# A change to a kernel

A Trainium2 kernel in raw Bass. Each change is traced through the code before it is run; then its result is given, and at the end why.

## The inputs

From the reference program:

~~~python
kernel_name = 'mk_vit_tower_d1_tok_img768_r4_859951'
~~~

The reference program's inputs, by name, type and shape:

~~~text
x: float32 [16, 3, 112, 112]
L0_tok_conv_w: float32 [192, 3, 16, 16]
L0_tok_conv_b: float32 [192]
L0_tok_pos_table: float32 [1024, 192]
L0_attn_W_Q: float32 [12, 192, 64]
L0_attn_b_Q: float32 [12, 64]
L0_attn_W_K: float32 [12, 192, 64]
L0_attn_b_K: float32 [12, 64]
L0_attn_W_V: float32 [12, 192, 64]
L0_attn_b_V: float32 [12, 64]
L0_attn_W_O: float32 [12, 64, 192]
L0_attn_b_O: float32 [192]
L0_ffn_gate_w: float32 [8, 192]
L0_ffn_w13: float32 [8, 1024, 192]
L0_ffn_w2: float32 [8, 192, 512]
L0_ffn_norm_w: float32 [8, 192]
~~~

## The kernel

This version passes the check below. Parts that the changes do not touch are left out, as marked.

~~~python
from contextlib import ExitStack
import numpy as np
import concourse.bass as bass
from concourse import mybir
IMAGES, CHANNELS, SIDE, PATCH = 16, 3, 112, 16
PER_SIDE = SIDE // PATCH
TOK = PER_SIDE * PER_SIDE
D = 192
DA, DR = 128, 64
HEADS, DH = 12, 64
QKV = HEADS * DH
HP = HEADS // 2
EXPERTS, TOPK, HID = 8, 2, 512
N = IMAGES * TOK
CAP = -(-5 * TOPK * N // (4 * EXPERTS))
GRID = 32
PT = 2 * TOK
PAIRS = IMAGES // 2
PH = 4
SLOT = 64
EVEN = TOK + 1
KC = CHANNELS * PATCH * PATCH // 128
STRIDE = 256
EROWS = (CAP + 1) // 2
EC = 2 * EROWS
# ... lines 26 to 31 stand in the diff
FAR = float(1 << 20)
# ... lines 33 to 39 stand in the diff
    parts = nc.dram_tensor("parts", [TOPK * N + EXPERTS * STRIDE, D], f32, kind="Internal").ap()
    with ExitStack() as ctx:
        def sb(name, shape, dt=f32):
            return ctx.enter_context(nc.sbuf_tensor(name, shape, dt))
        def sem(name):
            return ctx.enter_context(nc.semaphore(name))
# ... lines 46 to 50 left out
        ident = columns[:, 0:128]
# ... lines 52 to 55 left out
        eno = rowwise[:, 3 * D:3 * D + TOPK * EXPERTS].rearrange("q (k e) -> q k e", k=TOPK)
        tno = rowwise[:, 3 * D + TOPK * EXPERTS:].rearrange("q (p k c) -> q p k c", k=TOPK, c=2)
        earlier = sb("earlier", [PT, PT], bf16)
        ones = sb("ones", [PT, PT], bf16)
# ... lines 60 to 63 left out
        gatec = sb("gatec", [D // 2, 2, EXPERTS])
# ... lines 65 to 86 left out
        h2T = sb("h2T", [D // 2, 2, PT])
# ... lines 88 to 90 left out
        scale2 = sb("scale2", [PT, PH, 2])
        shift2 = sb("shift2", [PT, PH, 2])
        bscale = sb("bscale", [PT, PH, 2])
        row = sb("row", [PT, 2, TOPK, XW])
# ... lines 95 to 113 stand in the diff
        raw13 = [raw[:, j * RAW:(j + 1) * RAW] for j in range(2)]
        wsp = wqkv[:].rearrange("q w s c n -> q (w s c n)")[:, 0:8 * W13].rearrange("q (j s c n) -> q j s c n", j=2, s=2, c=2)
        cwe = sb("cwe", [EROWS, EXPERTS, 2])
        toke = sb("toke", [EROWS, EXPERTS, 2], u32)
        zeA = sb("zeA", [128, 2, 2, EC], f32r)
        zeR = sb("zeR", [128, 2, EC], f32r)
        tokens_row = sb("tokens_row", [EROWS, N])
        member = sb("member", [EROWS, len(ONCHIP), N], f32r)
        yo = sb("yo", [EROWS, len(ONCHIP), 2, D], f32r)
        xflat = xp[:].rearrange("p a c t -> p (a c t)")
        w2s = xflat[:, 0:2 * JT * D].rearrange("p (j t d) -> p j t d", j=2, t=JT)
        xe = xflat[:, 2 * JT * D:2 * JT * D + 4 * XW].rearrange("p (j r d) -> p j r d", j=2, r=2)
# ... lines 126 to 131 left out
        ps = ctx.enter_context(nc.psum_tensor("ps", [128, 8, 512], f32))
# ... lines 133 to 138 left out
        ld_e = [sem(f"ld_e{j}") for j in range(2)]
        y_zeroed, all_zeroed, filler_ready = (sem(x) for x in ("y_zeroed", "all_zeroed", "filler_ready"))
        conv_done, yt_done, v_done, qk_done = (sem(x) for x in ("conv_done", "yt_done", "v_done", "qk_done"))
        s_done, pt_done, z_done, wo_done = (sem(x) for x in ("s_done", "pt_done", "z_done", "wo_done"))
        h2t_done, lg_done, before_done = (sem(x) for x in ("h2t_done", "lg_done", "before_done"))
        h_ready, mv_ready, rstd_ready, y_ready, hb_ready = (sem(x) for x in ("h_ready", "mv_ready", "rstd_ready", "y_ready", "hb_ready"))
        yhi_ready, ylo_ready, v_ready, q_ready = (sem(x) for x in ("yhi_ready", "ylo_ready", "v_ready", "q_ready"))
        k_ready, whi_ready, wlo_ready = (sem(x) for x in ("k_ready", "whi_ready", "wlo_ready"))
        sm_ready, exp_ready, p_ready = (sem(x) for x in ("sm_ready", "exp_ready", "p_ready"))
        pt_ready, z_ready = (sem(x) for x in ("pt_ready", "z_ready"))
        h2_ready, mv2_ready, scale2_ready, index_ready = (sem(x) for x in ("h2_ready", "mv2_ready", "scale2_ready", "index_ready"))
        h2T_ready, row_ready, bscale_ready = (sem(x) for x in ("h2T_ready", "row_ready", "bscale_ready"))
        bvx_ready, bo_done, bo_ready = (sem(x) for x in ("bvx_ready", "bo_done", "bo_ready"))
        both_ready, gap_ready, ratio_ready = (sem(x) for x in ("both_ready", "gap_ready", "ratio_ready"))
        before_read, slot_ready, seen_ready, base_ready = (sem(x) for x in ("before_read", "slot_ready", "seen_ready", "base_ready"))
        scattered = [[sem(f"scattered{a}{k}") for k in range(TOPK)] for a in range(2)]
        dve_seq, pool_seq = sem("dve_seq"), sem("pool_seq")
        et_done, gu_done, down_done = sem("et_done"), sem("gu_done"), sem("down_done")
# ... lines 157 to 163 stand in the diff
        CA = KC // 2
        FIRST, LAST = range(PH), range(PH, PAIRS)
        EARLY = PH + 2
        block = ctx.enter_context(nc.Block())
        def conv_bank(p):
# ... lines 169 to 177 stand in the diff
            return (s + PH + 1,) if -1 <= s < 3 else ()
        def quarter(t, b):
            n = PAIRS // QUARTERS
            return t[b * n * PT:(b + 1) * n * PT, :].rearrange("(p q) d -> q p d", q=PT)
        def quarter_of(t, b):
            n = PAIRS // QUARTERS
# ... lines 184 to 193 left out
        def _(sp):
            def load_w13(e, j):
                sp.dma_start(raw13[j], w13[e]).then_inc(ld_w[j], 16)
            def load_w2(e, j):
                sp.dma_start(w2s[:, j], w2[e]).then_inc(ld_d[j], 16)
            def load_slots(e, j):
                sp.dma_start(xe[:, j], slots[bass.ds(e * STRIDE, STRIDE), :].rearrange("(p two) d -> p two d", two=2)).then_inc(ld_e[j], 16)
# ... lines 201 to 203 left out
            for p in FIRST[1:]:
                sp.dma_start(xp[:, p], patches[p]).then_inc(ld_x[p], 16)
            for p in FIRST:
                if p < 3:
                    sp.dma_start(raw[:, p * 2 * QKV:(p + 1) * 2 * QKV], w_qkv[p]).then_inc(ld_qkv[p], 16)
                sp.wait_ge(conv_done, p + 1)
                sp.dma_start(xp[:, p], patches[PH + p]).then_inc(ld_x[p], 16)
            sp.dma_start(wo[:], w_o).then_inc(ld_wo, 16)
            for e in range(EXPERTS):
                sp.dma_start(slots[e * STRIDE:(e + 1) * STRIDE, :], blank[e * STRIDE:(e + 1) * STRIDE, :]).then_inc(zeroed, 16)
            sp.dma_start(parts[0:TOPK * N, :].rearrange("(q n) d -> q (n d)", q=LAID), zeros).then_inc(zeroed, 16)
            sp.wait_ge(wlo_ready, 3)
            for j in range(2):
                load_w13(j, j)
            sp.wait_ge(conv_done, PAIRS)
# ... lines 219 to 237 stand in the diff
            sp.wait_ge(down_done, 2 * (EXPERTS - 2))
            load_w2(EXPERTS - 1, 1)
            all_sent(sp)
            for b in range(PARTS):
                for k in range(TOPK):
                    load_part(sp, k, b)
            for b in range(QUARTERS):
                sp.wait_ge(out_ready, b + 1)
                sp.dma_start(quarter(out, b), quarter_of(base, b)).then_inc(stored, 16)
            sp.wait_ge(stored, 16 * QUARTERS)
        @block.tensor
        def _(pe):
            mm = nc.tensor.matmul
            def conv(p):
# ... lines 252 to 256 left out
                for c in range(KC):
                    if p == 0 and c % CA == 0:
                        pe.wait_ge(ld_conv[c // CA], 16)
                    last = mm(ps[0:PT, conv_bank(p), 0:D], xp[:, p % PH, c, :], convw[:, c, :], start=(c == 0), stop=(c == KC - 1))
# ... lines 261 to 328 left out
            def transpose_p(p):
                pe.wait_ge(p_ready, p + 1)
                pe.wait_ge(v_ready, p + 1)
                for hp in range(HP):
                    last = nc.tensor.transpose(ps[:, 2 + hp // 3, (hp % 3) * 128:(hp % 3 + 1) * 128],
                                               prob[:, p % 2, 2 * hp:2 * hp + 2].rearrange("p a t -> p (a t)"), ident[:])
                last.then_inc(pt_done, 1)
            def outputs(p):
# ... lines 337 to 339 left out
                for hp in range(HP):
                    for i in range(2):
                        r = slice(SLOT * i, SLOT * (i + 1))
                        for a in range(2):
                            hd = 2 * hp + a
                            last = mm(ps[DH * a:DH * (a + 1), 4 + i, hp * TOK:(hp + 1) * TOK], v[r, p % PH, DH * hd:DH * (hd + 1)], probT[r, hp, a, :],
                                      start=True, stop=True)
                last.then_inc(z_done, 1)
            def project(p):
# ... lines 349 to 351 left out
                pe.wait_ge(h_ready, PAIRS)
                for c in range(HP):
                    last = mm(ps[0:PT, 6, 0:D], zs[:, p % 2, c, :], wo[:, c, :], start=(c == 0), stop=(c == HP - 1))
                last.then_inc(wo_done, 1)
            def transpose_h2(p):
                pe.wait_ge(h2_ready, p + 1)
                for c in range(2):
                    last = nc.tensor.transpose(ps[0:D // 2, 6, 256 + c * PT:256 + (c + 1) * PT], h2[:, p % PH, c * D // 2:(c + 1) * D // 2], ident[0:PT, 0:PT])
# ... lines 360 to 378 stand in the diff
                pe.wait_ge(h_ready, PH)
                for c in range(HP):
                    mm(ps[0:PT, 7, 0:D], bvx[:, c, :], wo[:, c, :], start=(c == 0), stop=(c == HP - 1))
                for c in range(2):
                    last = mm(ps[0:D // 2, 7, 256:256 + EXPERTS], mean[:], gatew[:, c, :], start=(c == 0), stop=(c == 1))
                last.then_inc(bo_done, 1)
            def keep_busy(n, bank):
                for _ in range(n):
                    mm(ps[:, bank, :], filler[:, 0:128], filler[:], start=True, stop=True)
# ... lines 388 to 404 left out
            for s in STEPS:
# ... lines 406 to 421 left out
                if s == PH - 2:
                    transpose_y(PAIRS - 1)
                if in_pairs(s):
                    outputs(s)
                if in_pairs(s - 1):
                    transpose_h2(s - 1)
                if in_pairs(s - 2):
# ... lines 429 to 436 stand in the diff
            def transpose_x(e, j):
                for r in range(2):
                    c = r * EROWS
                    nc.tensor.transpose(ps[:, j, c:c + EROWS], xe[0:EROWS, j, r, 0:DA], ident[0:EROWS, 0:EROWS])
                    last = nc.tensor.transpose(ps[0:DR, j, EC + c:EC + c + EROWS], xe[0:EROWS, j, r, DA:D], ident[0:EROWS, 0:EROWS])
                last.then_inc(et_done, 1)
            def gate_up(e):
                j = e % 2
                pe.wait_ge(zehi_ready, e + 1)
                pe.wait_ge(elo_ready, e + 1)
                for jt in range(JT):
                    if e >= 1:
                        pe.wait_ge(hT_ready, JT * (e - 1) + jt + 1)
                    for u in range(2):
# ... lines 451 to 454 left out
                        if jt == 0 and u == 0:
                            pe.wait_ge(zelo_ready, e + 1)
                        mm(o, wsp[:, j, 0, 0, w], zeA[:, j, 1, :], start=False, stop=False)
                        mm(o, wsp[:, j, 0, 1, w], zeR[:, j, :], start=False, stop=False)
                        last = mm(o, wsp[:, j, 1, 1, w], zeR[:, j, :], start=False, stop=True)
                    last.then_inc(gu_done, 1)
            def down(e):
# ... lines 462 to 464 left out
                for r in range(2):
                    if (e - 1, r) in ONCHIP:
                        pe.wait_ge(yolo_ready, ONCHIP.index((e - 1, r)) + 1)
                    elif e >= 1:
                        pe.wait_ge(ye_ready, 2 * (e - 1) + r + 1)
                    for jt in range(JT):
# ... lines 471 to 480 stand in the diff
                if i == 0:
                    pe.wait_ge(zelo_ready, EXPERTS)
                    pe.wait_ge(hT_ready, JT * (EXPERTS - 1) + 2)
                for p in range(PAIRS):
                    o = ps[0:PT, p // 2, (p % 2) * D:(p % 2 + 1) * D]
                    mm(o, member[:, i, p * PT:(p + 1) * PT], yo[:, i, 0, :], start=(i == 0 and p % 2 == 0), stop=False)
                    last = mm(o, member[:, i, p * PT:(p + 1) * PT], yo[:, i, 1, :], start=False, stop=(i == len(ONCHIP) - 1 and p % 2 == 1))
                    if i == len(ONCHIP) - 1 and p % 2:
                        last.then_inc(combined, 1)
            gate_up(0)
            for e in range(EXPERTS - 2):
                gate_up(e + 1)
                pe.wait_ge(ld_e[e % 2], 16 * (e // 2 + 2))
                pe.wait_ge(zelo_ready, e + 1)
# ... lines 495 to 504 left out
        def _(act):
            A = nc.scalar.activation
# ... lines 507 to 533 left out
            def weigh_second(p):
                act.wait_ge(gap_ready, p + 1)
                if p >= 2:
                    act.wait_ge(bscale_ready, p - 1)
                act.wait_ge(scale2_ready, p + 1)
                A(ratio[:, p % 2:p % 2 + 1], gap[:, p % 2:p % 2 + 1], ACT.Exp, scale=scale2[:, p % PH, 0:1]).then_inc(ratio_ready, 1)
# ... lines 540 to 552 left out
            def rows(p):
                act.wait_ge(scale2_ready, p + 1)
                if p == 0:
                    act.wait_ge(ld_rowwise, 16)
                if p >= 2:
                    for k in range(TOPK):
                        act.wait_ge(scattered[p % 2][k], 16 * (p // 2))
                A(row[:, p % 2, :, 0:D], h2[:, p % PH, None, :].to_broadcast([PT, TOPK, D]), ACT.Identity, scale=scale2[:, p % PH, 1:2],
                  bias=shift2[:, p % PH, 1:2])
                A(row[:, p % 2, :, D + 1:D + 3], tno[:, p], ACT.Copy).then_inc(row_ready, 1)
            def transposed_h2(p):
                act.wait_ge(h2t_done, p + 1)
                if p >= 1:
                    act.wait_ge(lg_done, p)
                A(h2T[:], ps[0:D // 2, 6, 256:256 + 2 * PT].rearrange("q (c t) -> q c t", c=2), ACT.Copy).then_inc(h2T_ready, 1)
            def bases_of(p):
                act.wait_ge(bscale_ready, p + 1)
                A(base[:, p, :], h2[:, p % PH, :], ACT.Identity, scale=bscale[:, p % PH, 0:1], bias=bscale[:, p % PH, 1:2]).then_inc(base_ready, 1)
            def split_hi(e, c):
                j = e % 2
                if c == 0:
                    act.wait_ge(ld_w[j], 16 * (e // 2 + 1))
                A(wsp[:, j, 0, c, :], raw13[j][:, c * W13:(c + 1) * W13], ACT.Copy).then_inc(ehi_ready, 1)
# ... lines 576 to 580 left out
            y_hi(2)
            y_hi(3)
            split_qkv(2)
            act.wait_ge(ld_columns, 16)
# ... lines 585 to 599 stand in the diff
                    values(s + 1)
                if s == PH - 2:
# ... lines 602 to 620 stand in the diff
                A(zeA[:, j, 0, :], ps[:, j, 0:EC], ACT.Copy, scale=raw13[j][:, 2 * W13:2 * W13 + 1])
                A(zeR[0:DR, j, :], ps[0:DR, j, EC:2 * EC], ACT.Copy, scale=raw13[j][0:DR, 2 * W13 + 1:2 * W13 + 2]).then_inc(zehi_ready, 1)
            def silu(e, jt):
                act.wait_ge(gu_done, JT * e + jt + 1)
                if e >= 1:
                    act.wait_ge(hT_ready, JT * (e - 1) + jt + 1)
                A(sg[:, jt, :], ps[:, 2 + jt, 0:EC], ACT.Silu).then_inc(sg_ready, 1)
            def weigh(e):
                j = e % 2
                act.wait_ge(toke_ready, e + 1)
                for r in range(2):
                    act.wait_ge(down_done, 2 * e + r + 1)
                    if (e, r) in ONCHIP:
                        A(yo[:, ONCHIP.index((e, r)), 0, :], ps[0:EROWS, 6 + r, 0:D], ACT.Copy, scale=cwe[:, e, r:r + 1]).then_inc(yohi_ready, 1)
# ... lines 635 to 637 left out
                    A(ye[0:EROWS, j, r, :], ps[0:EROWS, 6 + r, 0:D], ACT.Copy, scale=cwe[:, e, r:r + 1]).then_inc(ye_ready, 1)
# ... lines 639 to 641 left out
                silu(0, jt)
            for e in range(EXPERTS - 2):
                for jt in range(JT):
                    silu(e + 1, jt)
# ... lines 646 to 651 stand in the diff
                silu(EXPERTS - 1, jt)
            weigh(EXPERTS - 1)
        @block.gpsimd
        def _(pool):
            P = nc.gpsimd
            P.memset(filler[:], 0.0).then_inc(filler_ready, 1)
            P.memset(mhalf[:], -0.5)
            P.memset(yA[:].bitcast(f32), 0.0)
            P.memset(yR[:].bitcast(f32), 0.0).then_inc(y_zeroed, 1)
            P.memset(qT[:], 0.0)
# ... lines 662 to 678 left out
            def scales2(p):
                nonlocal n
                a, q = p % 2, p % PH
                pool.wait_ge(mv2_ready, p + 1)
                P.tensor_scalar(ve2[:, a, 0:1], mv2[:, a, 1:2], 1.0, LN_EPS, ALU.mult, ALU.add).then_inc(pool_seq, 1)
                P.tensor_scalar(ve2[:, a, 1:2], mv2[:, a, 1:2], RMS_GAIN, RMS_BIAS, ALU.mult, ALU.add).then_inc(pool_seq, 1)
                P.tensor_scalar(shift2[:, q, 0:1], mv2[:, a, 0:1], -1.0, 0.0, ALU.mult, ALU.add).then_inc(pool_seq, 1)
                pool.wait_ge(pool_seq, n + 3)
                P.tensor_tensor(scale2[:, q, :], ve2[:, a, :], mhalf[:], ALU.pow).then_inc(pool_seq, 1)
                n += 4
                pool.wait_ge(pool_seq, n)
                P.tensor_tensor(shift2[:, q, 1:2], shift2[:, q, 0:1], scale2[:, q, 1:2], ALU.mult).then_inc(scale2_ready, 1)
            def biased(p):
                pool.wait_ge(y_ready, p + 1)
                pool.wait_ge(bo_ready, 1)
                P.tensor_tensor(h[:, p, :], h[:, p, :], bo[:], ALU.add).then_inc(hb_ready, 1)
            def scatter(p):
                pool.wait_ge(row_ready, p + 1)
                pool.wait_ge(slot_ready, p + 1)
                if p == 0:
                    pool.wait_ge(zeroed, 16 * (EXPERTS + 1))
                for k in range(TOPK):
                    P.indirect_dma_start(slots, bass.IndirectOffsetOnAxis(slot[:, p % PH, k:k + 1], 0), row[:, p % 2, k, :], None,
# ... lines 702 to 719 stand in the diff
                        continue
                    pool.wait_ge(toke_ready, e + 1)
                    pool.wait_ge(ye_ready, 2 * e + r + 1)
                    P.indirect_dma_start(parts, bass.IndirectOffsetOnAxis(toke[:, e, r:r + 1], 0), ye[0:EROWS, e % 2, r, :], None,
                                         bounds_check=TOPK * N + EXPERTS * STRIDE - 1, oob_is_err=True).then_inc(sent[e % 2][r], 16)
        @block.vector
        def _(dve):
            V = nc.vector
            n = 0
            def mark(ins):
                nonlocal n
                n += 1
                ins.then_inc(dve_seq, 1)
                return n
            def then(ins):
                dve.wait_ge(dve_seq, mark(ins))
# ... lines 736 to 746 left out
            def y_lo(p):
                dve.wait_ge(yhi_ready, p + 1)
                q, bank = p % PH, yt_bank(p)
                def two(t):
# ... lines 751 to 760 left out
            def soften(p):
# ... lines 762 to 765 left out
                then(V.reduce_max(largest, masked, AX.X))
                if p >= 2:
                    dve.wait_ge(exp_ready, p - 1)
                V.tensor_tensor(sm[:, a].rearrange("q (b h) t -> q b h t", b=2), masked, largest[:, :, :, None].to_broadcast([128, 2, 6, TOK]),
                                ALU.subtract).then_inc(sm_ready, 1)
            def normalise(p):
                a = p % 2
                dve.wait_ge(exp_ready, p + 1)
                then(V.reduce_sum(ssum[:, a, :], prob[:, a, :, 0:TOK], AX.X))
                then(V.reciprocal(srec[:, a, :], ssum[:, a, :]))
# ... lines 776 to 782 stand in the diff
                    if p >= PH:
                        dve.wait_ge(base_ready, p - PH + 1)
                    V.tensor_tensor(h2[:, p % PH, :], ps[0:PT, 6, 0:D], h[:, p, :], ALU.add).then_inc(h2_ready, 1)
                if in_pairs(r):
                    dve.wait_ge(lg_done, r + 1)
                    largest = mark(V.max(top[:, a, :], lg))
                if in_pairs(p):
                    dve.wait_ge(h2_ready, p + 1)
                    if p >= 2:
                        dve.wait_ge(scale2_ready, p - 1)
                    moments = mark(V.bn_stats(stats2[:, p % 2, :], h2[:, p % PH, :]))
                if in_pairs(r):
                    dve.wait_ge(dve_seq, largest)
                    if r >= 2:
                        dve.wait_ge(ratio_ready, r - 1)
                    V.tensor_scalar(gap[:, a:a + 1], top[:, a, 1:2], top[:, a, 0:1], None, ALU.subtract).then_inc(gap_ready, 1)
                    V.max_index(topi[:, a, :], top[:, a, :], lg).then_inc(index_ready, 1)
                if in_pairs(p):
                    dve.wait_ge(dve_seq, moments)
# ... lines 802 to 841 stand in the diff
                last = V.tensor_tensor(wsp[:, j, 1, half, :], raw13[j][:, half * W13:(half + 1) * W13], wsp[:, j, 0, half, :].bitcast(f32), ALU.subtract)
                if half:
                    last.then_inc(elo_ready, 1)
            def split_qkv(w, c):
                dve.wait_ge(whi_ready, w + 1)
                last = V.tensor_tensor(wqkv[:, w, 1, c, :], raw[:, (2 * w + c) * QKV:(2 * w + c + 1) * QKV], wqkv[:, w, 0, c, :].bitcast(f32), ALU.subtract)
                if c:
                    last.then_inc(wlo_ready, 1)
# ... lines 850 to 866 left out
            for w in (1, 2):
                for c in range(2):
                    split_qkv(w, c)
# ... lines 870 to 876 stand in the diff
                    place_rows(s - 3)
                if in_pairs(s + 2) and s != PH - 2:
                    soften(s + 2)
                for p in normed(s):
                    norm(p)
                if s == -1:
                    dve.wait_ge(bo_done, 1)
                    V.tensor_tensor(bo[:], ps[0:PT, 7, 0:D], bo[:], ALU.add)
                    V.tensor_tensor(gatec[:], gatew, ps[0:D // 2, 7, None, 256:256 + EXPERTS].to_broadcast([D // 2, 2, EXPERTS]), ALU.subtract).then_inc(bo_ready, 1)
# ... lines 886 to 892 stand in the diff
                if in_pairs(s + 2) and s != PH - 2:
# ... lines 894 to 909 stand in the diff
                                       ALU.mult, ALU.subtract).then_inc(zelo_ready, 1)
# ... lines 911 to 921 stand in the diff
            def weigh_lo(i):
                e, r = ONCHIP[i]
                dve.wait_ge(yohi_ready, i + 1)
                V.scalar_tensor_tensor(yo[:, i, 1, :], ps[0:EROWS, 6 + r, 0:D], cwe[:, e, r:r + 1], yo[:, i, 0, :].bitcast(f32),
                                       ALU.mult, ALU.subtract).then_inc(yolo_ready, 1)
            for e in range(2):
# ... lines 928 to 938 stand in the diff
                members(i)
            for i in range(2):
                weigh_lo(i)
# ... lines 942 to 945 left out
            n4 = PAIRS // PARTS
            for b in range(PARTS):
                for k in range(TOPK):
                    dve.wait_ge(ld_part[k][b], 16)
                    added = mark(V.tensor_tensor(base[:, n4 * b:n4 * (b + 1), :], base[:, n4 * b:n4 * (b + 1), :], part[:, k, n4 * b:n4 * (b + 1), :], ALU.add))
                    dve.wait_ge(dve_seq, added)
# ... lines 952 to 954 left out
def kernel(x, L0_tok_conv_w, L0_tok_conv_b, L0_tok_pos_table, L0_attn_W_Q, L0_attn_b_Q, L0_attn_W_K, L0_attn_b_K,
# ... lines 956 to 958 left out
    A = np.asarray
# ... lines 960 to 964 left out
    def rows(a):
        return np.broadcast_to(A(a).reshape(1, -1), (PT, A(a).size))
# ... lines 967 to 972 left out
    w13 = [np.concatenate([parts(A(L0_ffn_w13)[e].T), parts(A(L0_ffn_norm_w)[e][:, None])], axis=1) for e in range(EXPERTS)]
    blank = np.zeros((EXPERTS * STRIDE, XW), np.float32)
# ... lines 975 to 983 left out
    arrays = {
        "patches": px,
        "conv_w": A(L0_tok_conv_w).reshape(D, KC, 128).transpose(2, 1, 0),
        "w_qkv": np.stack([qkv(L0_attn_W_Q), qkv(L0_attn_W_K), qkv(L0_attn_W_V)]),
        "w_o": A(L0_attn_W_O).reshape(HP, 128, D).transpose(1, 0, 2),
        "w13": np.stack(w13),
        "w2": A(L0_ffn_w2).transpose(0, 2, 1).reshape(EXPERTS, JT, 128, D).transpose(0, 2, 1, 3),
        "by_column": np.concatenate([np.eye(128, dtype=np.float32), head_bias(L0_attn_b_Q), head_bias(L0_attn_b_K), head_bias(L0_attn_b_V), gate], axis=1),
        "by_row": np.concatenate([pos, rows(L0_tok_conv_b), rows(L0_attn_b_O), rows(np.tile(np.arange(EXPERTS, dtype=np.float32), TOPK)),
                                  number], axis=1),
        "before": np.triu(np.ones((PT, PT), np.float32), 1).astype(mybir.dt.np(mybir.dt.bfloat16)),
        "masking": np.concatenate([np.eye(128), np.tile(causal, (1, 2 * 3))], axis=1).astype(mybir.dt.np(mybir.dt.bfloat16)),
# ... lines 996 to 1001 stand in the diff
    for name, a in arrays.items():
        feed[name] = np.ascontiguousarray(a)
        args.append(nc.dram_tensor(name, feed[name].shape, mybir.dt.from_np(feed[name].dtype), kind="ExternalInput").ap())
    out = nc.dram_tensor("out", (N, D), mybir.dt.float32, kind="ExternalOutput").ap()
    vit_block(nc, *args, out)
    got = run_bass_kernel_spmd(nc, [feed], core_ids=[0])
    return got.results[0]["out"].reshape(IMAGES, TOK, D)
~~~

## The check

Each version is built for the chip and then run in the instruction-level simulator with its race detector on. The run must end, and the outputs must be finite and agree with the reference within bounds. A version can fail by a data race, a semaphore race, a deadlock, NaN or inf, wrong values, a read of memory that it has not written, or a refusal by the build. The simulator fills memory that was never written with NaN and refuses most reads of bytes that still belong to an earlier tile. The race detector takes semaphore waits and drains, with what follows from them, as order. Queue order serves between TensorE's matmuls and transposes, except in the row-tile case below; on another engine it does not order a compute instruction's write after an earlier compute instruction's read, whatever the distance. It also counts as data races, when nothing orders them, two engines on one PSUM bank and 32-partition quadrant, reads included; two matmuls from different row tiles of one tiling mode into one bank and quadrant; and two Pool instructions in which different Q7 cores both read or both write the same 16 partitions, the cores being counted from each operand's start partition. A wait on an engine's compute instruction covers its earlier compute instructions. Most reads of SBUF or PSUM bytes last written under another tensor's name are refused, padding included.

## Change 1, to the kernel above

~~~diff
--- before.py
+++ after.py
@@ -26,6 +26,7 @@
 JT = HID // 128
 XW = D + 4
 LAID = 112
+NEAR = 2
 ONCHIP = ((EXPERTS - 2, 0), (EXPERTS - 2, 1), (EXPERTS - 1, 0), (EXPERTS - 1, 1))
 PARTS = 2
 QUARTERS = 4
@@ -33,7 +34,7 @@
 LN_EPS, RMS_EPS = 1e-5, 1e-6
 RMS_GAIN, RMS_BIAS = 1.0 + RMS_EPS / 4, LN_EPS * RMS_EPS / 4
 IGNORE = -100000.0
-def vit_block(nc, patches, conv_w, w_qkv, w_o, w13, w2, by_column, by_row, before, masking, blank, zeros, numbers, out):
+def vit_block(nc, patches, conv_w, w_qkv, w_o, w13, w2, by_column, by_row, before, masking, blank, zeros, numbers, places, out):
     f32, f32r, bf16, u32 = mybir.dt.float32, mybir.dt.float32r, mybir.dt.bfloat16, mybir.dt.uint32
     ALU, ACT, AX = mybir.AluOpType, mybir.ActivationFunctionType, mybir.AxisListType
     slots = nc.dram_tensor("slots", [EXPERTS * STRIDE, XW], f32, kind="Internal").ap()
@@ -95,19 +96,23 @@
         top = sb("top", [PT, 2, 8])
         topi = sb("topi", [PT, 2, 8], u32)
         oneh = sb("oneh", [PT, 2, TOPK, EXPERTS])
-        both = sb("both", [PT, 2, EXPERTS], bf16)
+        both = sb("both", [PT, PAIRS, EXPERTS], bf16)
         seen = sb("seen", [PT, EXPERTS], bf16)
         gap = sb("gap", [PT, 2])
         ratio = sb("ratio", [PT, 2])
-        picked = sb("picked", [PT, TOPK, EXPERTS])
-        place = sb("place", [PT, TOPK])
-        far = sb("far", [PT, TOPK])
+        picked = sb("picked", [PT, 2, TOPK, EXPERTS])
+        place = sb("place", [PT, 2, TOPK])
+        far = sb("far", [PT, 2, TOPK])
         first = sb("first", [PT, 2, TOPK])
-        slotf = sb("slotf", [PT, TOPK])
+        slotf = sb("slotf", [PT, 2, TOPK])
         slot = sb("slot", [PT, PH, TOPK], u32)
-        wsum = sb("wsum", [PT, 1])
+        wsum = sb("wsum", [PT, 2])
         share = sb("share", [PT, 2, TOPK])
-        csum = sb("csum", [PT, 1])
+        csum = sb("csum", [PT, 2])
+        slotw = sb("slotw", [PT, 2, TOPK])
+        places_row = sb("places_row", [PT, NEAR, EC])
+        onehot = sb("onehot", [PT, 2, NEAR, EC])
+        late = sb("late", [EROWS, NEAR, 2, XW - D])
         base = sb("base", [PT, PAIRS, D])
         W13 = 2 * HID
         RAW = 2 * W13 + 2
@@ -157,7 +162,7 @@
         zehi_ready, zelo_ready, sg_ready, hT_ready = (sem(x) for x in ("zehi_ready", "zelo_ready", "sg_ready", "hT_ready"))
         ehi_ready, elo_ready, toke_ready, ye_ready = (sem(x) for x in ("ehi_ready", "elo_ready", "toke_ready", "ye_ready"))
         sent = [[sem(f"sent{j}{r}") for r in range(2)] for j in range(2)]
-        ld_numbers = sem("ld_numbers")
+        ld_numbers, ld_places, ld_late, onehot_ready = (sem(x) for x in ("ld_numbers", "ld_places", "ld_late", "onehot_ready"))
         ld_part = [[sem(f"ld_part{k}{b}") for b in range(PARTS)] for k in range(TOPK)]
         member_ready, yohi_ready, yolo_ready, combined = (sem(x) for x in ("member_ready", "yohi_ready", "yolo_ready", "combined"))
         out_ready, stored = sem("out_ready"), sem("stored")
@@ -169,9 +174,11 @@
             return PH + p if p < PH else p if p < EARLY else 6
         def yt_bank(p):
             return p if p < PH else 7 if p < PAIRS - 2 else p % 2
-        STEPS = range(-2, PAIRS + 3)
+        STEPS = range(-2, PAIRS + 2)
         def in_pairs(p):
             return 0 <= p < PAIRS
+        def gate_bank(p):
+            return 7 if p < PAIRS - 1 else 6
         def embedded(s):
             return (s + EARLY + 2,) if -2 <= s < 0 else ()
         def normed(s):
@@ -219,19 +226,32 @@
             for j in range(2):
                 load_w2(j, j)
             sp.dma_start(tokens_row[:], numbers).then_inc(ld_numbers, 16)
+            sp.dma_start(places_row[:].rearrange("q e n -> q (e n)"), places).then_inc(ld_places, 16)
+            for a in range(2):
+                for k in range(TOPK):
+                    sp.wait_ge(scattered[a][k], 16 * (PAIRS - 2) // 2)
+            for e in range(NEAR):
+                load_slots(e, e)
+            for e in range(NEAR):
+                sp.wait_ge(elo_ready, e + 1)
+                sp.wait_ge(zelo_ready, e + 1)
+                load_w13(e + 2, e)
             for a in range(2):
                 for k in range(TOPK):
                     sp.wait_ge(scattered[a][k], 16 * PAIRS // 2)
-            load_slots(0, 0)
-            load_slots(1, 1)
+            for e in range(NEAR):
+                sp.wait_ge(et_done, e + 1)
+                load_slots(e + 2, e)
+                sp.dma_start(late[:, e], slots[bass.ds(e * STRIDE, EC), D:XW].rearrange("(p two) d -> p two d", two=2)).then_inc(ld_late, 16)
             for e in range(EXPERTS - 2):
                 j = e % 2
-                sp.wait_ge(elo_ready, e + 1)
-                sp.wait_ge(zelo_ready, e + 1)
-                load_w13(e + 2, j)
-                sp.wait_ge(et_done, e + 1)
-                sp.wait_ge(toke_ready, e + 1)
-                load_slots(e + 2, j)
+                if e >= NEAR:
+                    sp.wait_ge(elo_ready, e + 1)
+                    sp.wait_ge(zelo_ready, e + 1)
+                    load_w13(e + 2, j)
+                    sp.wait_ge(et_done, e + 1)
+                    sp.wait_ge(toke_ready, e + 1)
+                    load_slots(e + 2, j)
                 if e >= 1:
                     sp.wait_ge(down_done, 2 * e)
                     load_w2(e + 1, 1 - j)
@@ -360,19 +380,22 @@
                 last.then_inc(h2t_done, 1)
             def logits(p):
                 pe.wait_ge(h2T_ready, p + 1)
-                if p >= 1:
+                if p == 0:
+                    pe.wait_ge(ylo_ready, PH + 2)
+                elif p < PAIRS - 1:
                     pe.wait_ge(before_read, p)
-                else:
-                    pe.wait_ge(ylo_ready, PH + 2)
                 for c in range(2):
-                    last = mm(ps[0:PT, 7, 256:256 + EXPERTS], h2T[:, c, :], gatec[:, c, :], start=(c == 0), stop=(c == 1))
+                    last = mm(ps[0:PT, gate_bank(p), 256:256 + EXPERTS], h2T[:, c, :], gatec[:, c, :], start=(c == 0), stop=(c == 1))
                 last.then_inc(lg_done, 1)
             def count_before(p):
                 pe.wait_ge(both_ready, p + 1)
-                if p >= 1:
+                if 1 <= p < PAIRS - 2:
                     pe.wait_ge(seen_ready, p)
-                mm(ps[0:PT, 7, 264:264 + EXPERTS], earlier[:], both[:, p % 2, :], start=True, stop=False)
-                mm(ps[0:PT, 7, 264:264 + EXPERTS], ones[:], seen[:], start=False, stop=True).then_inc(before_done, 1)
+                counts = ps[0:PT, gate_bank(p), 264:264 + EXPERTS]
+                mm(counts, earlier[:], both[:, p, :], start=True, stop=False)
+                for near in range(PAIRS - 3, p):
+                    mm(counts, ones[:], both[:, near, :], start=False, stop=False)
+                mm(counts, ones[:], seen[:], start=False, stop=True).then_inc(before_done, 1)
             def bias_values():
                 pe.wait_ge(ld_wo, 16)
                 pe.wait_ge(bvx_ready, 1)
@@ -429,8 +452,8 @@
                     count_before(s - 2)
                 for p in embedded(s):
                     conv(p)
-                if s >= PAIRS - 1:
-                    keep_busy((6, 6, 6, 18)[s - PAIRS + 1], 3)
+                if PAIRS - 1 <= s < PAIRS + 2:
+                    keep_busy((2, 2, 6)[s - PAIRS + 1], 3)
                 if s == PH - 2:
                     queries_keys(1)
                     scores(s + 2)
@@ -471,10 +494,21 @@
                         last = mm(ps[0:EROWS, 6 + r, 0:D], hT[:, j, jt, r * EROWS:(r + 1) * EROWS], w2s[:, j, jt, :],
                                   start=(jt == 0), stop=(jt == JT - 1))
                     last.then_inc(down_done, 1)
-            for e in range(2):
+            def gather(e):
+                pe.wait_ge(sm_ready, PAIRS)
+                for n, p in enumerate((PAIRS - 2, PAIRS - 1)):
+                    pe.wait_ge(row_ready, p + 1)
+                    pe.wait_ge(onehot_ready, 2 * e + n + 1)
+                    mm(ps[:, e, 0:EC], row[:, p % 2, 0, 0:DA], onehot[:, p % 2, e, :], start=(n == 0), stop=False)
+                    mm(ps[0:DR, e, EC:2 * EC], row[:, p % 2, 0, DA:D], onehot[:, p % 2, e, :], start=False, stop=False)
                 pe.wait_ge(ld_e[e], 16)
-                transpose_x(e, e)
-            keep_busy(4, 2)
+                for r in range(2):
+                    c = r * EROWS
+                    mm(ps[0:DR, e, EC + c:EC + c + EROWS], xe[0:EROWS, e, r, DA:D], ident[0:EROWS, 0:EROWS], start=False, stop=False)
+                    last = mm(ps[:, e, c:c + EROWS], xe[0:EROWS, e, r, 0:DA], ident[0:EROWS, 0:EROWS], start=False, stop=(r == 1))
+                last.then_inc(et_done, 1)
+            for e in range(NEAR):
+                gather(e)
             def combine(i):
                 pe.wait_ge(member_ready, i + 1)
                 pe.wait_ge(yolo_ready, i + 1)
@@ -585,15 +619,15 @@
             act.wait_ge(all_zeroed, 1)
             queries_keys(0, range(HP))
             A(bvx[:], bv[:, :, None].to_broadcast([128, HP, PT]), ACT.Copy).then_inc(bvx_ready, 1)
-            for s in STEPS:
+            for s in range(-2, PAIRS):
                 if in_pairs(s):
                     diagonal(s)
                 if s in (0, 1, 2):
                     y_hi(PH + s)
                 if in_pairs(s - 2):
                     rows(s - 2)
-                if s in (PAIRS - 2, PAIRS - 1):
-                    split_hi(s - PAIRS + 2, 0)
+                if s == PAIRS - 1:
+                    split_hi(1, 1)
                 if in_pairs(s + 2) and s != PH - 2:
                     exponentials(s + 2)
                 if in_pairs(s + 1):
@@ -602,19 +636,22 @@
                     y_hi(PAIRS - 1)
                 if in_pairs(s):
                     outputs(s)
-                if s == PAIRS:
-                    split_hi(1, 1)
                 if in_pairs(s - 1):
                     transposed_h2(s - 1)
                 if in_pairs(s - 2):
                     weigh_second(s - 2)
                 if in_pairs(s - 3):
                     bases_of(s - 3)
-                if s == PAIRS - 2:
-                    split_hi(0, 1)
+                if PH <= s < PAIRS - 1:
+                    split_hi((s - PH) // 2, s % 2)
                 if s == PH - 2:
                     queries_keys(1, range(HP))
                     exponentials(s + 2)
+            transposed_h2(PAIRS - 1)
+            bases_of(PAIRS - 3)
+            for p in (PAIRS - 2, PAIRS - 1):
+                rows(p)
+                weigh_second(p)
             def x_hi(e):
                 j = e % 2
                 act.wait_ge(et_done, e + 1)
@@ -646,6 +683,9 @@
                     if jt < 2:
                         split_hi(e + 2, jt)
                 x_hi(e + 2)
+                if e == 0:
+                    for p in (PAIRS - 2, PAIRS - 1):
+                        bases_of(p)
                 weigh(e)
             weigh(EXPERTS - 2)
             for jt in range(JT):
@@ -702,18 +742,25 @@
                                          bounds_check=EXPERTS * STRIDE - 1, oob_is_err=False).then_inc(scattered[p % 2][k], 16)
             for p in range(EARLY):
                 norm(p)
-            for s in STEPS:
+            for s in range(-1, PAIRS):
                 for p in embedded(s - 1):
                     norm(p)
                 if in_pairs(s):
                     biased(s)
                 if in_pairs(s - 3):
                     scatter(s - 3)
-                if in_pairs(s - 1):
+                if in_pairs(s - 1) and s < PAIRS - 1:
                     scales2(s - 1)
-                if in_pairs(s - 2):
+                if in_pairs(s - 2) and s < PAIRS - 1:
                     pool.wait_ge(before_done, s - 1)
-                    P.tensor_tensor(seen[:], seen[:], both[:, s % 2, :], ALU.add).then_inc(seen_ready, 1)
+                    P.tensor_tensor(seen[:], seen[:], both[:, s - 2, :], ALU.add).then_inc(seen_ready, 1)
+            scatter(PAIRS - 3)
+            scales2(PAIRS - 2)
+            scales2(PAIRS - 1)
+            for e in range(NEAR):
+                pool.wait_ge(ld_e[e], 16)
+            scatter(PAIRS - 2)
+            scatter(PAIRS - 1)
             for e in range(EXPERTS):
                 for r in range(2):
                     if (e, r) in ONCHIP:
@@ -776,7 +823,7 @@
                 V.tensor_tensor(prob[:, a, :, 0:TOK], prob[:, a, :, 0:TOK], srec[:, a, :, None].to_broadcast([128, HEADS, TOK]), ALU.mult).then_inc(p_ready, 1)
             def residual_and_choose(p, r):
                 a = r % 2
-                lg = ps[0:PT, 7, 256:256 + EXPERTS]
+                lg = ps[0:PT, gate_bank(r), 256:256 + EXPERTS]
                 if in_pairs(p):
                     dve.wait_ge(wo_done, p + 1)
                     dve.wait_ge(hb_ready, p + 1)
@@ -802,40 +849,87 @@
                     V.bn_aggr(mv2[:, p % 2, :], stats2[:, p % 2, :]).then_inc(mv2_ready, 1)
                 if in_pairs(r):
                     dve.wait_ge(index_ready, r + 1)
-                    if r >= 2:
-                        dve.wait_ge(seen_ready, r - 1)
-                    onehot = mark(V.tensor_tensor(oneh[:, a], eno[:], topi[:, a, 0:TOPK, None].to_broadcast([PT, TOPK, EXPERTS]), ALU.is_equal))
+                    chosen = mark(V.tensor_tensor(oneh[:, a], eno[:], topi[:, a, 0:TOPK, None].to_broadcast([PT, TOPK, EXPERTS]), ALU.is_equal))
                     V.tensor_scalar(first[:, a, :], topi[:, a, 0:TOPK], float(STRIDE), None, ALU.mult)
-                    dve.wait_ge(dve_seq, onehot)
-                    V.tensor_tensor(both[:, a, :], oneh[:, a, 0, :], oneh[:, a, 1, :], ALU.add).then_inc(both_ready, 1)
-            def place_rows(r):
-                a, q = r % 2, r % PH
+                    dve.wait_ge(dve_seq, chosen)
+                    V.tensor_tensor(both[:, r, :], oneh[:, a, 0, :], oneh[:, a, 1, :], ALU.add).then_inc(both_ready, 1)
+            def pick(r):
                 dve.wait_ge(before_done, r + 1)
-                V.tensor_tensor(picked[:], oneh[:, a], ps[0:PT, 7, 264:264 + EXPERTS][:, None, :].to_broadcast([PT, TOPK, EXPERTS]), ALU.mult).then_inc(before_read, 1)
+                V.tensor_tensor(picked[:, r % 2], oneh[:, r % 2], ps[0:PT, gate_bank(r), 264:264 + EXPERTS][:, None, :].to_broadcast([PT, TOPK, EXPERTS]),
+                                ALU.mult).then_inc(before_read, 1)
+            def weighed(r):
+                a = r % 2
                 dve.wait_ge(ratio_ready, r + 1)
-                total = mark(V.tensor_scalar(wsum[:], ratio[:, a:a + 1], 1.0, None, ALU.add))
+                return mark(V.tensor_scalar(wsum[:, a:a + 1], ratio[:, a:a + 1], 1.0, None, ALU.add))
+            def count_up(r):
                 dve.wait_ge(before_read, r + 1)
-                placed = mark(V.reduce_sum(place[:], picked[:], AX.X))
+                return mark(V.reduce_sum(place[:, r % 2, :], picked[:, r % 2], AX.X))
+            def halve(r, total):
                 dve.wait_ge(dve_seq, total)
-                halves = mark(V.reciprocal(share[:, a, 0:1], wsum[:]))
+                return mark(V.reciprocal(share[:, r % 2, 0:1], wsum[:, r % 2:r % 2 + 1]))
+            def settle(r, placed):
+                a = r % 2
                 dve.wait_ge(dve_seq, placed)
-                V.tensor_scalar(far[:], place[:], float(CAP), FAR, ALU.is_ge, ALU.mult)
-                slotted = mark(V.tensor_tensor(slotf[:], first[:, a, :], place[:], ALU.add))
+                V.tensor_scalar(far[:, a, :], place[:, a, :], float(CAP), FAR, ALU.is_ge, ALU.mult)
+                return mark(V.tensor_tensor(slotf[:, a, :], first[:, a, :], place[:, a, :], ALU.add))
+            def share_out(r, halves):
+                a = r % 2
                 dve.wait_ge(dve_seq, halves)
-                shared = mark(V.tensor_scalar(share[:, a, 1:2], ratio[:, a:a + 1], share[:, a, 0:1], None, ALU.mult))
+                return mark(V.tensor_scalar(share[:, a, 1:2], ratio[:, a:a + 1], share[:, a, 0:1], None, ALU.mult))
+            def file_rows(r, slotted):
+                a = r % 2
                 if r >= 2:
                     for k in range(TOPK):
                         dve.wait_ge(scattered[a][k], 16 * (r // 2))
                 dve.wait_ge(dve_seq, slotted)
-                filed = mark(V.tensor_tensor(slot[:, q, :], slotf[:], far[:], ALU.add))
+                return mark(V.tensor_tensor(slot[:, r % PH, :], slotf[:, a, :], far[:, a, :], ALU.add))
+            def weigh_rows(r, shared):
+                a = r % 2
                 dve.wait_ge(dve_seq, shared)
-                V.scalar_tensor_tensor(row[:, a, :, D], place[:], float(CAP), share[:, a, :], ALU.is_lt, ALU.mult).then_inc(slot_ready, 1)
+                V.scalar_tensor_tensor(row[:, a, :, D], place[:, a, :], float(CAP), share[:, a, :], ALU.is_lt, ALU.mult).then_inc(slot_ready, 1)
+            def base_scales(r):
+                a, q = r % 2, r % PH
+                dve.wait_ge(slot_ready, r + 1)
+                kept = csum[:, a:a + 1]
+                then(V.reduce_sum(kept, row[:, a, :, D], AX.X))
+                dve.wait_ge(scale2_ready, r + 1)
+                V.tensor_scalar(bscale[:, q, 0:1], kept, scale2[:, q, 0:1], 1.0, ALU.mult, ALU.add)
+                V.scalar_tensor_tensor(bscale[:, q, 1:2], kept, scale2[:, q, 0:1], shift2[:, q, 0:1], ALU.mult, ALU.mult).then_inc(bscale_ready, 1)
+            def place_rows(r):
+                pick(r)
+                total = weighed(r)
+                placed = count_up(r)
+                halves = halve(r, total)
+                slotted = settle(r, placed)
+                shared = share_out(r, halves)
+                filed = file_rows(r, slotted)
+                weigh_rows(r, shared)
                 dve.wait_ge(dve_seq, filed)
-                dve.wait_ge(slot_ready, r + 1)
-                then(V.reduce_sum(csum[:], row[:, a, :, D], AX.X))
-                dve.wait_ge(scale2_ready, r + 1)
-                V.tensor_scalar(bscale[:, q, 0:1], csum[:], scale2[:, q, 0:1], 1.0, ALU.mult, ALU.add)
-                V.scalar_tensor_tensor(bscale[:, q, 1:2], csum[:], scale2[:, q, 0:1], shift2[:, q, 0:1], ALU.mult, ALU.mult).then_inc(bscale_ready, 1)
+                base_scales(r)
+            def place_last():
+                u, w = PAIRS - 2, PAIRS - 1
+                pick(u)
+                pick(w)
+                placed = [count_up(r) for r in (u, w)]
+                slotted = [settle(r, placed[r - u]) for r in (u, w)]
+                for r in (u, w):
+                    dve.wait_ge(dve_seq, slotted[r - u])
+                    mark(V.tensor_tensor(slotw[:, r % 2, :], slotf[:, r % 2, :], far[:, r % 2, :], ALU.add))
+                dve.wait_ge(ld_places, 16)
+                dve.wait_ge(dve_seq, n)
+                for e in range(NEAR):
+                    for r in (u, w):
+                        mark(V.tensor_scalar(onehot[:, r % 2, e, :], places_row[:, e, :], slotw[:, r % 2, 0:1], None, ALU.is_equal))
+                    for r in (u, w):
+                        dve.wait_ge(dve_seq, n - 1 + r - u)
+                        V.scalar_tensor_tensor(onehot[:, r % 2, e, :], places_row[:, e, :], slotw[:, r % 2, 1:2], onehot[:, r % 2, e, :],
+                                               ALU.is_equal, ALU.add).then_inc(onehot_ready, 1)
+                for r in (u, w):
+                    filed = file_rows(r, slotted[r - u])
+                    halves = halve(r, weighed(r))
+                    shared = share_out(r, halves)
+                    dve.wait_ge(dve_seq, filed)
+                    weigh_rows(r, shared)
             def split_lo(e, half):
                 j = e % 2
                 dve.wait_ge(ehi_ready, 2 * e + half + 1)
@@ -870,7 +964,7 @@
             dve.wait_ge(ld_columns, 16)
             dve.wait_ge(all_zeroed, 1)
             keys(0, range(HP))
-            for s in STEPS:
+            for s in range(-2, PAIRS + 1):
                 if s == PH - 1:
                     normalise(PH)
                 if in_pairs(s - 3):
@@ -886,7 +980,8 @@
                 if s in (0, 1, 2):
                     y_lo(PH + s)
                 if s == PAIRS - 1:
-                    split_lo(0, 0)
+                    dve.wait_ge(v_done, PAIRS)
+                    split_lo(1, 0)
                 residual_and_choose(s - 1, s - 2)
                 if s == PH - 2:
                     y_lo(PAIRS - 1)
@@ -894,16 +989,21 @@
                     normalise(s + 2)
                 for p in embedded(s):
                     embed(p)
+                if s in (PAIRS - 3, PAIRS - 2):
+                    split_lo(0, s - PAIRS + 3)
                 if s == PAIRS - 1:
-                    split_lo(0, 1)
+                    split_lo(1, 1)
                 if s == PH - 2:
                     keys(1, range(HP))
                     soften(s + 2)
+            residual_and_choose(PAIRS, PAIRS - 1)
+            place_last()
             def x_lo(e):
                 j = e % 2
-                dve.wait_ge(ld_e[j], 16 * (e // 2 + 1))
-                V.tensor_copy(cwe[:, e, :], xe[0:EROWS, j, :, D])
-                V.tensor_copy(toke[:, e, :], xe[0:EROWS, j, :, D + 1]).then_inc(toke_ready, 1)
+                if e >= NEAR:
+                    dve.wait_ge(ld_e[j], 16 * (e // 2 + 1))
+                    V.tensor_copy(cwe[:, e, :], xe[0:EROWS, j, :, D])
+                    V.tensor_copy(toke[:, e, :], xe[0:EROWS, j, :, D + 1]).then_inc(toke_ready, 1)
                 dve.wait_ge(zehi_ready, e + 1)
                 V.scalar_tensor_tensor(zeA[:, j, 1, :], ps[:, j, 0:EC], raw13[j][:, 2 * W13:2 * W13 + 1], zeA[:, j, 0, :].bitcast(f32), ALU.mult, ALU.subtract)
                 V.scalar_tensor_tensor(zeR[DR:128, j, :], ps[0:DR, j, EC:2 * EC], raw13[j][0:DR, 2 * W13 + 1:2 * W13 + 2], zeR[0:DR, j, :].bitcast(f32),
@@ -911,11 +1011,10 @@
             def gated(e, jt):
                 dve.wait_ge(sg_ready, JT * e + jt + 1)
                 V.tensor_tensor(hT[:, e % 2, jt, :], sg[:, jt, :], ps[:, 2 + jt, EC:2 * EC], ALU.mult).then_inc(hT_ready, 1)
-            dve.wait_ge(v_done, PAIRS)
-            for k in range(TOPK):
-                dve.wait_ge(scattered[1][k], 16 * PAIRS // 2)
-            for half in range(2):
-                split_lo(1, half)
+            def late_rows(e):
+                dve.wait_ge(ld_late, 16 * NEAR)
+                V.tensor_copy(cwe[:, e, :], late[:, e, :, 0])
+                V.tensor_copy(toke[:, e, :], late[:, e, :, 1]).then_inc(toke_ready, 1)
             def members(i):
                 e, r = ONCHIP[i]
                 V.tensor_scalar(member[:, i, :], tokens_row[:], xe[0:EROWS, e % 2, r, D + 2:D + 3], None, ALU.is_equal).then_inc(member_ready, 1)
@@ -928,11 +1027,16 @@
                 x_lo(e)
             for jt in range(JT):
                 gated(0, jt)
+            for r in (PAIRS - 2, PAIRS - 1):
+                base_scales(r)
             for e in range(EXPERTS - 2):
                 for jt in range(JT):
                     gated(e + 1, jt)
                     if jt < 2:
                         split_lo(e + 2, jt)
+                if e == 0:
+                    for near in range(NEAR):
+                        late_rows(near)
                 x_lo(e + 2)
             dve.wait_ge(ld_numbers, 16)
             for i in range(len(ONCHIP)):
@@ -996,6 +1100,7 @@
         "blank": blank,
         "zeros": np.zeros((LAID, TOPK * N * D // LAID), np.float32),
         "numbers": np.broadcast_to(np.arange(N, dtype=np.float32), (EROWS, N)),
+        "places": np.broadcast_to(np.concatenate([e * STRIDE + 2 * np.arange(EROWS, dtype=np.float32) + r for e in range(NEAR) for r in range(2)]), (PT, NEAR * EC)),
     }
     nc = bacc.Bacc("TRN2", target_bir_lowering=False, num_devices=1)
     feed, args = {}, []
~~~

### Trace

1. Hunks in order.
- Constants: `NEAR = 2`, and a `places` argument.
- Buffers: `both` gets 8 slots. `picked, place, far, slotf, wsum, csum` get 2. New are `slotw, places_row, onehot, late`.
- Semaphores: `ld_places, ld_late, onehot_ready, ld_late` waits and increments (four names with `ld_numbers`).
- `STEPS` ends at s=9; `gate_bank(7)` is PSUM bank 6.
- SP: slots of experts 0 and 1 load after six pairs; then w13, then slots 2 and 3, then `late`.
- PE: `logits`, `count_before`, fewer `keep_busy`, and `gather` instead of `transpose_x` for e=0,1 (banks 0,1).
- ACT: earlier `split_hi`, a shorter loop with a tail, `bases_of(6,7)` late.
- Pool: a shorter loop, with the last scatters behind `ld_e`.
- DVE: `place_rows` is cut into parts, plus `place_last`, `late_rows`, earlier `split_lo`.
- Host: `places`.

2. Shapes. N=784, CAP=245, EROWS=123, EC=246. `places` holds 2·2·123=492 floats per row, and `places_row` is [98,2,246]. Its entry (e,r,p) is 256e+2p+r. `load_slots` views rows as `(p two)`, so partition p, row r is the same slot, and `c = r * EROWS` gives the same column order. `late[:, e]` is [123,2,4], and `slots[bass.ds(e * STRIDE, EC), D:XW]` gives 123×2×4. Growth is about 6 to 7 KiB per partition; the whole sum cannot be formed because declarations are left out. Tensor shapes agree.

3. Counting. Is any pair lost now that `seen` stops early? Pool adds `both[:, s - 2, :]` for s=2..6, hence pairs 0..4. Pair 5 waits `seen_ready` 5 and adds no near pair (`range(5, 5)`). Pair 6 adds `both[5]`; pair 7 adds 5 and 6. Pairs 6 and 7 need no wait, since `seen` is not written after the fifth update. Each update waits `before_done` s-1, hence follows PE's last read. With 8 slots, dropping DVE's `seen_ready` wait leaves no overwrite of `both`. Counts are right.

4. Bank 6 for pair 7. `logits(7)` writes columns 256:264 where `transpose_h2(7)` put its output. `pe.wait_ge(h2T_ready, p + 1)` with 8 follows ACT's read. The projection in columns 0:192 was read before `h2_ready` 8, which `transpose_h2(7)` awaits. `count_before(7)` waits `both_ready` 8, after DVE's logit reads in bank 6. Meanwhile `pick(6)` reads bank 7, a different bank. `down(0)` reuses bank 6 only behind `hT_ready`, from DVE work after `pick(7)`. `logits(6)` on bank 7 waits `before_read` 6, i.e. `pick(5)`. No collision.

5. The gather accumulation. The first mm into `ps[:, e, 0:EC]` has start=True over 128 partitions. By the Trainium skill's PSUM page this clears the bits of the entire bank in the written quadrants. The second mm, columns 246:492 on partitions 0..63, has start=False and finds clear bits, so it overwrites. The second pair and the `ident` products add. All columns of both areas are covered by n=0 before any add. 492 columns fit 512. All operands start at partition 0, so no different row tile arises. Both are fp32 forms: `row` and `onehot` are f32, and `xe` met the same `ident` in `transpose_x`. No operand problem is printed.

6. Could gather meet old readers of banks 0 and 1? It waits `sm_ready` 8, `row_ready` 7 and `onehot_ready` 1 first. The first and third cover every earlier DVE instruction, including the reads of scores, the second every earlier ACT one, including the evacuations of values. Closed for gather(0), and gather(1) follows it.

7. Does gather add a row twice? SP waits `16 * (PAIRS - 2) // 2` = 48 on all four scatter semaphores, so `xe` holds pairs 0..5. Pool waits `ld_e[0]` and `ld_e[1]` at 16 before `scatter(6)`, so 6 and 7 are absent from `xe` and come only by `onehot`. Dropped choices have 2^20 added in `slotw`, matching no place. A token's two choices lie in different experts, so the sum of the two equalities is 0 or 1. `row[..., 0, 0:D]` equals k=1's values, as `rows` broadcasts h2. The arithmetic is right.

8. Semaphore reuse. Can the 48 of SP be met by a later scatter? `scatter(6)` follows `ld_e`, which follows that wait. `file_rows(6)` waits 48 before `slot_ready` 7, which scatter(6) awaits; likewise pair 7. `ld_e[0]` rises to 32 only after SP's `scattered` 64, after Pool's wait, and after `et_done` 1, after PE's. `ld_late` has two DMAs and one wait for the full 32. Closed.

9. DVE trips. At s=8: `place_rows(5)`, then `residual_and_choose(7, 6)`; after the loop `residual_and_choose(8, 7)`, then `place_last`. `oneh[1]` for pair 7 overwrites pair 5's, whose `pick` was awaited by `before_read` 6. `first[1]` was read by `settle(5)`, awaited as `slotted`. `place[a]` was read by `weigh_rows`, awaited as `slot_ready` in `base_scales`. `far` is covered by `filed`, `picked` by `placed`, `wsum` by `halves`. `csum` reads have later awaited marks behind them. In `place_last`, each e makes two marks; `n - 1 + r - u` is n-1 then n, the right mark for each in-place second pass. `onehot_ready` rises u,w,u,w, matching `2 * e + n + 1`.

10. Is there a cycle? ACT's tail: `transposed_h2(7)`, `bases_of(5)` (bscale 6 from DVE s=8), `rows(6)` (scale2 7, scattered 48), `weigh_second(6)` (gap 7, bscale 5), then pair 7 (scattered[1] 48, bscale 6). Pool's `scatter(5)` needs `slot_ready` 6 from DVE s=8, whose place work needs ratio 6 from ACT s=7. `scales2(6)` and `scales2(7)` follow it; DVE's statistics for 7 need only scale2 6. `place_last` forms `onehot` before it waits for ratios. SP needs zelo 2, from x_lo(1), from gather(1), none of which needs `late`. Later, DVE's `late_rows` needs scattered 64 and `et_done` 2; `x_lo(2)` needs `x_hi(2)`, issued before `weigh(0)`. `bases_of(6)` needs `base_scales(6)`, issued before gated(1). No cycle.

11. Moved splits. wqkv has 3072 columns per weight. `wsp` j=0 occupies 0..4095 (Q and part of K), j=1 occupies 4096..8191 (K and part of V). `split_hi(0,0)` at ACT s=4 follows `queries_keys(1, range(HP))` at s=2. `split_lo(0,*)` at DVE s=5,6 reaches K columns 3072..4095, after `keys(1)` at s=2. `split_hi(1,*)` touches K at s=6,7, after exponentials that depend on all scores. `split_lo(1,0)` enters V columns behind `dve.wait_ge(v_done, PAIRS)`. The bodies of the queries and keys helpers are left out, but downstream score waits order the matmuls. The ehi counts 1..4 match the issue order (0,0),(0,1),(1,0),(1,1).

12. Late data. `cwe` and `toke` for e=0,1 come from `late` before `x_lo(2)`, so `toke_ready` counts 1,2,3 stay in order. SP overwrites `xe[e]` after `et_done`, and no other engine reads it for e<2. `base` for 6 and 7 is ordered to DVE's final adds by `zehi_ready` 4, a later ACT instruction. `late` reads slots after scattered 64.

13. Weighing. The riskiest new access is PE's gather from early-loaded slots while the last scatters follow. It is closed by Pool's `pool.wait_ge(ld_e[e], 16)` and the `row_ready`/`onehot_ready` waits. Residual risk is SBUF space and unseen lines. The forecast is a pass.

Verdict before the run: it passes the check (chance of passing: 82 in 100).

### Result

The version passed the check. It also gave the right result on a Trainium2 chip.

## Why change 1 passed

A near version failed with a data race:

~~~text
RaceCondition: Single-core race (core 0)
WRITE(csum) without proper synchronization with prior op READ(csum) which is DVE instruction #296, but this WRITE is only synchronized with DVE instructions through #294.
Prior Instruction I-3130 : DVE TensorScalarPtr out=[dt.float32@bscale_set+5:[[8, 98], [1, 1]]] in=[dt.float32@csum_set:[[1, 98], [1, 1]], dt.float32@scale2_set+4:[[8, 98], [1, 1]], dt.float32@shift2_set+4:[[8, 98], [1, 1]]] op0=AluOpType.mult reverse0=False op1=AluOpType.mult reverse1=False apply_transpose=False is_tensor_scalar_addr=False is_scalar_tensor_tensor=True is_tensor_tensor_scan=False negate_second_output=False  update:S[bscale_ready]++1
[cut]
~~~

From that version to this one:

~~~diff
--- before.py
+++ after.py
@@ -109,5 +109,5 @@
         wsum = sb("wsum", [PT, 2])
         share = sb("share", [PT, 2, TOPK])
-        csum = sb("csum", [PT, 1])
+        csum = sb("csum", [PT, 2])
         slotw = sb("slotw", [PT, 2, TOPK])
         places_row = sb("places_row", [PT, NEAR, EC])
@@ -891,8 +891,9 @@
                 a, q = r % 2, r % PH
                 dve.wait_ge(slot_ready, r + 1)
-                then(V.reduce_sum(csum[:], row[:, a, :, D], AX.X))
+                kept = csum[:, a:a + 1]
+                then(V.reduce_sum(kept, row[:, a, :, D], AX.X))
                 dve.wait_ge(scale2_ready, r + 1)
-                V.tensor_scalar(bscale[:, q, 0:1], csum[:], scale2[:, q, 0:1], 1.0, ALU.mult, ALU.add)
-                V.scalar_tensor_tensor(bscale[:, q, 1:2], csum[:], scale2[:, q, 0:1], shift2[:, q, 0:1], ALU.mult, ALU.mult).then_inc(bscale_ready, 1)
+                V.tensor_scalar(bscale[:, q, 0:1], kept, scale2[:, q, 0:1], 1.0, ALU.mult, ALU.add)
+                V.scalar_tensor_tensor(bscale[:, q, 1:2], kept, scale2[:, q, 0:1], shift2[:, q, 0:1], ALU.mult, ALU.mult).then_inc(bscale_ready, 1)
             def place_rows(r):
                 pick(r)
~~~

The easiest place to break is the new back-to-back tail, `for r in (PAIRS - 2, PAIRS - 1):` with `base_scales(r)`. In `place_rows` other awaited DVE work lies between one pair's `csum` reads and the next pair's write; here nothing does.

With one `csum` slot, pair 7's `reduce_sum` overwrites what pair 6's last instruction reads. The only wait issued between that read and this write, `dve.wait_ge(slot_ready, r + 1)`, is met by `weigh_rows(7)`, issued before that read, and the wait inside `then` comes after the write.

The near run's message fits. The prior reader is a DVE `TensorScalarPtr` on `csum_set` and `scale2_set+4`, so q = 2: pair 2 or 6, likely 6. The write is synchronized through #294, likely pair 6's awaited `reduce_sum`, but not with #296.

The line that prevents it is `csum = sb("csum", [PT, 2])`, used by `kept = csum[:, a:a + 1]`. Pair 7 now writes slot 1, last read for pair 5. Pair 6's `then` wait, on a later DVE instruction, covers that read. The check states the rule: queue order outside TensorE does not order a compute instruction's write after an earlier compute instruction's read, and a wait on an engine's compute instruction covers its earlier compute instructions.

The trace in hindsight. The forecast was right. Step 9 touched the deciding place with "`csum` reads have later awaited marks behind them". That is true, but it neither visited the tail of pairs 6 and 7 nor said that it holds there only because of the second slot.

Step 8 is false in "one wait for the full 32": `late_rows` is called for both `near` values, so that wait is issued twice, each time at 32. The conclusion stands. Step 1 is loose in "then slots 2 and 3, then `late`": SP's loop issues slots 2, `late[:, 0]`, slots 3, `late[:, 1]`; no later step rests on the other order.

Step 11 rested on left-out queries and keys helpers, and the space sum of step 2 on left-out declarations. The pass settles both for this build, and the chip run gave the right result.

To carry over. When calls once separated by other awaited work are moved back to back on one non-TensorE engine, check each scratch buffer's write against the previous call's last read, and find a wait or an explicit drain issued between them that covers that read, or a separate slot.
